# A change to a kernel

A Trainium2 kernel in raw Bass. Each change is traced through the code before it is run; then its result is given, and at the end why.

## The inputs

From the reference program:

~~~python
kernel_name = 'mk_audio_tower_d1_tok_audfeat512_r4_2a58a2'
~~~

The reference program's inputs, by name, type and shape:

~~~text
x: float32 [128, 750, 32]
L0_tok_W: float32 [512, 128]
L0_tok_b: float32 [128]
L0_attn_Wq: float32 [8, 128, 64]
L0_attn_Wk: float32 [8, 128, 64]
L0_attn_Wv: float32 [8, 128, 128]
L0_attn_Wlt: float32 [1024, 128]
L0_ffn_Wr: float32 [128, 8]
L0_ffn_br: float32 [8]
L0_ffn_W1: float32 [8, 128, 512]
L0_ffn_b1: float32 [8, 512]
L0_ffn_W2: float32 [8, 512, 128]
L0_ffn_b2: float32 [8, 128]
~~~

## The kernel

This version passes the check below. Parts that the changes do not touch are left out, as marked.

~~~python
from contextlib import ExitStack
import concourse.bass as bass
from concourse import mybir
ALU = mybir.AluOpType
ACT = mybir.ActivationFunctionType
F32 = mybir.dt.float32
F32R = mybir.dt.float32r
I32 = mybir.dt.int32
AX_X = mybir.AxisListType.X
P = 128
B, L, FEAT = 128, 750, 32
PATCH, STRIDE = 16, 8
S = (L - PATCH) // STRIDE + 1
D = 128
H, E = 8, 64
# ... lines 16 to 18 left out
T = B * S
ROW = STRIDE * FEAT
NROW = S + 1
KC = ROW // P
GB = 4
NG = B // GB
GT = GB * S
HH = H // 2
UN = 2 * GB
WARM = 4
LAG_T, LAG_TK, LAG_M, LAG_V = 2, 3, 4, 8
# ... lines 30 to 73 left out
assert 2 * T % TT == 0 and T % CT == 0 and GT <= 512 and HH * S == GT and H * S * D == S * H * D
def at_least(eng, sem, value):
    if isinstance(value, int) and value <= 0:
        return
    eng.wait_ge(sem, value)
def back(g, k, lag):
    k -= lag
    while k < 0:
        g, k = g - 1, k + UN
    return g, k
# ... lines 84 to 90 left out
def prepared(g, k):
    return UN * (g - 1) + k - 3 if isinstance(g, int) and g < WARM else -1
def head_of(n):
    return n // HH * HH + n % 2 * 2 + n % HH // 2
def exists(g):
    return not isinstance(g, int) or 0 <= g < NG
def build(nc, x, tok_w, tok_b, wq, wk, wv, wlt, wr, br, w1, b1, w2, b2, out):
# ... lines 98 to 102 left out
    ax_in = ax_dram.rearrange("(b f h i) -> b f h i", f=D, h=H, i=S)
    ax_rows = ax_dram.rearrange("(t c) -> t c", c=H * D)
    x_rows = x.rearrange("b l f -> b (l f)")
    with ExitStack() as ctx, nc.allow_non_contiguous_dma("biases once"):
        def sb(name, shape, dt=F32, stack=ctx):
            return stack.enter_context(nc.sbuf_tensor(name, shape, dt))
        def sem(name):
            return ctx.enter_context(nc.semaphore(name))
# ... lines 111 to 115 left out
        before, wrc = turnw[:, 0:P], turnw[:, D:LW]
# ... lines 117 to 146 left out
        w2s = sb("w2s", [P, NE, WB], F32R)
        w2raw, w2split = (t[:].rearrange("p e (c h d) -> p e c h d", c=FC, h=2) for t in (w2room, w2s))
        b2T = sb("b2T", [D, NE])
        wrs = sb("wrs", [D, NE])
        brs = sb("brs", [P, NE])
        before_r = sb("before_r", [P, P], F32R)
        ones_r = sb("ones_r", [P, P], F32R)
        power = sb("power", [P, GB])
        rank = sb("rank", [P, RT, NE])
        hidden = ExitStack()
        hid_h = sb("hid_h", [P, FC, TT], F32R, stack=hidden)
        hid_l = sb("hid_l", [P, FC, TT], F32R, stack=hidden)
        hidden.close()
        arow0 = sb("arow0", [P, RT, H * D])
        raw = arow0[:].rearrange("p r n -> p (r n)")
        hch0 = sb("hch0", [D, CT])
        first = ExitStack()
        tokw = sb("tokw", [P, 2 * KC, D], stack=first)
        tokb = sb("tokb", [D, 1], stack=first)
        wqk_h = sb("wqk_h", [D, H, 2 * E], F32R, stack=first)
        wqk_l = sb("wqk_l", [D, H, 2 * E], F32R, stack=first)
        wv_h = sb("wv_h", [D, H, D], F32R, stack=first)
        wv_l = sb("wv_l", [D, H, D], F32R, stack=first)
        w1last_b = sb("w1last_b", [P, NE // 2 * FF], stack=first)
        xin = sb("xin", [NROW, 2, GB, ROW], stack=first)
        xT = sb("xT", [P, KC, GB, NROW], stack=first)
        hT = sb("hT", [D, GT], stack=first)
        sixes = sb("sixes", [S, GB, 6], stack=first)
        moments = sb("moments", [S, GB, 2], stack=first)
        varA = sb("varA", [S, GB], stack=first)
        rstdA = sb("rstdA", [S, GB], stack=first)
        xcent = sb("xcent", [S, GB, D], stack=first)
# ... lines 179 to 186 stand in the diff
        expo = sb("expo", [S, 2, HH, S], stack=first)
# ... lines 188 to 199 stand in the diff
        w1last = (w1last_a, w1last_b[:])
        wv_raw = val[:].rearrange("d a b h i -> d (a b h i)")[:, 0:H * D].rearrange("d (h f) -> d h f", h=H)
        first.close()
        h1tok = sb("h1tok", [P, NT, D])
        padi = sb("padi", [1, NE], I32)
        whosei = sb("whosei", [1, TILES], I32)
        wherei = sb("wherei", [1, TILES], I32)
        fillers = sb("fillers", [1, 2, 2])
        real = sb("real", [1, 2, 2], I32)
        second = ExitStack()
        arow = [arow0, sb("arow1", [P, RT, H * D], stack=second)]
        hch = [hch0, sb("hch1", [D, CT], stack=second)]
        aT_h = sb("aT_h", [P, TURNS, CT], F32R, stack=second)
        aT_l = sb("aT_l", [P, TURNS, CT], F32R, stack=second)
        aT_f = sb("aT_f", [P, AC - HL, CT], stack=second)
        h1 = sb("h1", [D, 2, CT], stack=second)
        square = sb("square", [P, RT, D], stack=second)
        sb("behind_tiles", [P, 1072], stack=second)
        lgraw = sb("lgraw", [P, RT, NE + 1], stack=second)
        lean = lgraw[:, :, NE]
        varB = sb("varB", [P, RT], stack=second)
        rstdB = sb("rstdB", [P, 2, RT], stack=second)
        shift = sb("shift", [P, 2, RT], stack=second)
        lg = sb("lg", [P, RT, NE], stack=second)
        eq = sb("eq", [P, RT, NE], stack=second)
        key = sb("key", [P, RT, NE], stack=second)
        one = sb("one", [P, 2, RT, NE], stack=second)
        mask_line = sb("mask_line", [P, 2 * RT, NE], F32R, stack=second)
        mask = mask_line[:, RT - 1:2 * RT - 1]
        upto = sb("upto", [P, RT, NE], F32R, stack=second)
        place = sb("place", [P, RT, NE], stack=second)
        top = sb("top", [P, 12, RT], stack=second)
# ... lines 232 to 259 left out
        yT = sb("yT", [D, 2, TT], stack=third)
        ytok = sb("ytok", [P, 2, TR, D], stack=third)
        third.close()
        fourth = ExitStack()
        sb("tile_room", [P, 2 * W1B + WRING * WB + XRING * TR * ROWW + 6 * TT + 2 * TR * D], stack=fourth)
        yearly = sb("yearly", [P, 8, RT, D], stack=fourth)
        early = [room[:, s] for room, n in ((yearly, 8), (ylt, EARLY - 8)) for s in range(n)]
        low_in = early + [ywide[:, s] for s in range(NCH - EARLY)]
        high_in = [ywide[:, s] for s in range(NCH - EARLY, WIDE)]
        high_in += early[0:NCH - len(high_in)]
        fourth.close()
        bank = [ctx.enter_context(nc.psum_tensor(f"bank{i}", [P, 512], F32))[:] for i in (0, 1)]
        pair_ps = ctx.enter_context(nc.psum_tensor("pair_ps", [P, 1024], F32))
        bank += [pair_ps[:, 0:512], pair_ps[:, 512:1024]]
        bank += [ctx.enter_context(nc.psum_tensor(f"bank{i}", [P, 512], F32))[:] for i in (4, 5, 6, 7)]
        front_ps, probT_ps, mix_ps, val_ps = bank[0:2], bank[4:6], bank[6], bank[7]
        score_ps = pair_ps[0:S].rearrange("i (u n) -> i u n", u=2)[:, :, 0:GT].rearrange("i u (k t j) -> i u k t j", k=2, t=2)
        opening_x, opening_qk = ((front_ps[1], bank[2]), (bank[4], bank[5])), (front_ps[1], bank[2], bank[3], bank[4])
        turn_ps, proj_ps, count_ps = (bank[0], bank[1], bank[4], bank[7]), bank[6], bank[5]
        hl_ps = pair_ps[:].rearrange("p (a n) -> p a n", a=2)[:, :, 0:2 * LW].rearrange("p a (b w) -> p a b w", b=2)
        tok_ps = [hl_ps[:, r // 2, r % 2, 0:D] for r in range(RT)]
        xt_ps, hid_ps, y_ps, yt_ps = bank[0], (bank[1], bank[4], bank[7], bank[2]), (bank[6], bank[5]), bank[3]
        sum_ps = hid_ps
        ws_small, ws_tok, ws_qk, ws_v, ws_lt, ws_1 = (sem(n) for n in (
            "ws_small", "ws_tok", "ws_qk", "ws_v", "ws_lt", "ws_1"))
        ws_2 = [sem(f"ws_2_{e}") for e in range(NE)]
        cs = sem("cs")
        wqkh_kept, wqkl_kept = (sem(n) for n in ("wqkh_kept", "wqkl_kept"))
        split_v, split_lt, high_kept, low_kept, split_c = (sem(n) for n in (
            "split_v", "split_lt", "high_kept", "low_kept", "split_c"))
        ws_b1, ws_last, w1_based, ws_b2 = (sem(n) for n in ("ws_b1", "ws_last", "w1_based", "ws_b2"))
        x_in = [sem("x_in0"), sem("x_in1")]
        hp_kept = sem("hp_kept")
# ... lines 293 to 305 stand in the diff
        a_in = [sem(f"a_in{k}") for k in range(PIECES)]
        h_in = [sem("h_in0"), sem("h_in1")]
        aT_done, aTh_kept, aTl_kept, proj_done, h1_kept = (sem(n) for n in (
            "aT_done", "aTh_kept", "aTl_kept", "proj_done", "h1_kept"))
        wrc_done, wrc_kept, lean_kept, square_kept, var2_kept, rstd2_kept, shift_kept = (sem(n) for n in (
            "wrc_done", "wrc_kept", "lean_kept", "square_kept", "var2_kept", "rstd2_kept", "shift_kept"))
        route, mask_kept, gap_kept, gapexp_kept, count_done, posi_kept = (sem(n) for n in (
            "route", "mask_kept", "gap_kept", "gapexp_kept", "count_done", "posi_kept"))
        trow_kept, res_done, res_kept, goal_kept = (sem(n) for n in (
            "trow_kept", "res_done", "res_kept", "goal_kept"))
        scattered = [sem("scattered0"), sem("scattered1")]
        passed, padi_kept, table_set, ready_kept = (sem(n) for n in (
            "passed", "padi_kept", "table_set", "ready_kept"))
        table, pads_in, spares_in = (sem(n) for n in ("table", "pads_in", "spares_in"))
        tile_in = [sem(f"tile_in{i}") for i in range(XRING)]
        w1_in = [sem("w1_in0"), sem("w1_in1")]
        w2_in = [sem(f"w2_in{i}") for i in range(WRING)]
        xt_done, xh_kept, xl_kept = (sem(n) for n in ("xt_done", "xh_kept", "xl_kept"))
        hid_done, hidh_kept, hidl_kept, part_done = (sem(n) for n in ("hid_done", "hidh_kept", "hidl_kept", "part_done"))
        yT_kept, yt_done, ytok_kept = (sem(n) for n in ("yT_kept", "yt_done", "ytok_kept"))
        y_out = [sem("y_out0"), sem("y_out1")]
        low_landed = [sem(f"low_landed{i}") for i in range(-(-NCH // LOWS))]
# ... lines 328 to 336 stand in the diff
        def three(dst, wh, wl, vh, vl, start, stop):
            mm(dst, wh, vh, start=start, stop=False)
            mm(dst, wh, vl, start=False, stop=False)
            return mm(dst, wl, vh, start=False, stop=stop)
        def steps_first(eng, step):
            for g in range(WARM):
                for k in range(UN):
                    step(g, k, g // 2, g % 2)
            with eng.Fori(WARM // 2, NG // 2 - 1) as i:
                for q in (0, 1):
                    for k in range(UN):
                        step(2 * i + q, k, i, q)
            for g in (NG - 2, NG - 1):
                for k in range(UN):
                    step(g, k, NG // 2 - 1, g % 2)
            for k in range(LAG_V):
                step(NG, k, NG // 2, 0)
        def steps_second(eng, chunk):
            chunk(0, 0, 0, True)
            for n in range(NE // 2):
                chunk(2 * n + 1, n, 1, True)
                chunk(2 * n + 2, n + 1, 0, True)
            with eng.Fori(NE // 2, (NCH - 3) // 2) as i:
                chunk(2 * i + 1, i, 1, True)
                chunk(2 * i + 2, i + 1, 0, True)
            chunk(NCH - 2, (NCH - 3) // 2, 1, True)
            chunk(NCH - 1, (NCH - 1) // 2, 0, False)
        def tiles(eng, step):
            for n in range(UNROLLED):
                step(n, n // XRING, n % XRING)
            with eng.Fori(UNROLLED // XRING, (TILES - 2) // XRING) as i:
                for q in range(XRING):
# ... lines 369 to 393 left out
        def _(sp):
            def load_x(g, i, q):
                at_least(sp, xT_done, KC * (g - 1))
                if isinstance(g, int):
                    src = x_rows[g * GB:(g + 1) * GB, 0:NROW * ROW]
                else:
                    src = x_rows[bass.ds(g * GB, GB), 0:NROW * ROW]
                sp.dma_start(xin[:, q], src.rearrange("b (r c) -> r b c", c=ROW)).then_inc(x_in[q], 16)
            def store_h(g):
                at_least(sp, hp_kept, g + 1)
                n = GT // RT
# ... lines 405 to 424 left out
            def step(g, k, i, q):
# ... lines 426 to 430 left out
                if isinstance(g, int) and g == NG - 1 and k == 0:
                    sp.wait_ge(low_kept, NE)
                    for half in (0, 1):
                        sp.wait_ge(val_out[half], 16 * (CT // GT + 1))
                    load_a(0, 0, 0)
                gv, h = back(g, k, LAG_V)
                if h % HH == HH - 1 and exists(gv):
                    half = h // HH
                    at_least(sp, val_kept, H * gv + h + 1)
                    dst = ax_in[gv * GB:(gv + 1) * GB] if isinstance(gv, int) else ax_in[bass.ds(gv * GB, GB)]
                    sp.dma_start(dst[:, :, half * HH:(half + 1) * HH, :].rearrange("b f h i -> f b (h i)"),
# ... lines 442 to 546 left out
        def _(pool):
# ... lines 548 to 551 left out
                return count[0]
            const(pool.memset(ident[:], 0.0))
            const(pool.memset(average[:], 1.0 / D))
            const(pool.memset(center[:], -1.0 / D))
            const(pool.memset(power[:], -0.5))
            const(pool.memset(ones[:], 1.0))
            const(pool.memset(before[:], 1.0))
            pool.wait_ge(cs, count[0])
            const(pool.affine_select(out=ident[:], in_=ident[:], compare_op=ALU.not_equal, fill=1.0, base=0,
                                     pattern=[[-1, P]], channel_multiplier=1))
            const(pool.affine_select(out=center[:], in_=center[:], compare_op=ALU.not_equal, fill=1.0 - 1.0 / D,
                                     base=0, pattern=[[-1, P]], channel_multiplier=1))
            const(pool.affine_select(out=before[:], in_=before[:], compare_op=ALU.is_gt, fill=0.0, base=0,
                                     pattern=[[1, P]], channel_multiplier=-1))
            assert count[0] == 9
            for e in range(NE):
                const(pool.memset(rank[:, :, e:e + 1], float(NE - e)))
            def low_w(src, high, low, n):
                pool.wait_ge(high_kept, n + 1)
                nc.gpsimd.tensor_tensor(low, src, high.bitcast(F32), ALU.subtract).then_inc(low_kept, 1)
            def scale_prob(g, k):
                n = UN * g + k
                at_least(pool, inv_kept, UN // 2 * g + k // 2 + 1)
                at_least(pool, exp_kept, UN // 2 * g + k // 2 + 1)
                at_least(pool, probT_done, n - 1)
                nc.gpsimd.tensor_tensor(prob[:, k % 2], expo[:, k % 2],
                                        inv[:, k % 2].unsqueeze(2).to_broadcast([S, HH, S]), ALU.mult).then_inc(prob_kept, 1)
            def root(g):
                at_least(pool, var_kept, g + 1)
                at_least(pool, xtok_kept, g)
                nc.gpsimd.tensor_tensor(rstdA[:], varA[:], power[0:S, :], ALU.pow).then_inc(rstd_kept, 1)
            def scale_xtok(g):
# ... lines 584 to 606 stand in the diff
                    scale_xtok(g + 1)
                if k == 1 and exists(g + 1):
                    turn_round(g + 1)
# ... lines 610 to 618 stand in the diff
                    pool.dma_start(raw, w1.rearrange("e d f -> d e f")).then_inc(ws_1, 16)
                if isinstance(g, int) and g == 0 and k in (4, 5):
                    half = k - 4
                    pool.dma_start(w1last[half].rearrange("p (e f) -> p e f", e=NE // 2),
                                   w1[NE // 2 * half:NE // 2 * (half + 1), D - 1, :].partition_broadcast(P)
                                   ).then_inc(ws_last, 16)
                if isinstance(g, int) and g == 1 and k == 0:
                    pool.wait_ge(ws_1, 16)
                    pool.dma_start(raw[D - 1:D, :], b1.rearrange("(o e) f -> o (e f)", o=1)).then_inc(ws_b1, 16)
                j = prepared(g, k)
                if j >= 0 and j % 2 == 0 and j // 2 < NE:
                    e = j // 2
                    if e == 0:
                        pool.wait_ge(ws_b1, 16)
                        pool.wait_ge(ws_last, 32)
                    at = slice(e * FF, (e + 1) * FF)
                    base_at = e % (NE // 2) * FF
                    nc.gpsimd.tensor_tensor(raw[0:D - 1, at], raw[0:D - 1, at],
                                            w1last[e // (NE // 2)][0:D - 1, base_at:base_at + FF], ALU.subtract).then_inc(w1_based, 1)
                if j >= 3 and j % 2 == 1 and (j - 3) // 2 < NE:
                    e = (j - 3) // 2
                    low_w(raw[:, e * FF:(e + 1) * FF], w1s[:, e, 0:FF], w1s[:, e, FF:W1B], e)
            steps_first(pool, step)
            first_part_computed(pool)
            pool.dma_start(b2T[:], b2.rearrange("e d -> d e")).then_inc(ws_b2, 16)
            first_part_over(pool)
            laid = [0]
            def lay(ins):
                laid[0] += 1
                ins.then_inc(goal_kept, 1)
                pool.wait_ge(goal_kept, laid[0])
            lay(pool.iota(base[:], pattern=[[ROOM, NE]], base=0, channel_multiplier=0,
# ... lines 651 to 730 left out
        def _(act):
            A = nc.scalar.activation
# ... lines 733 to 736 left out
            def keep_xT(g, c, room=front_ps[1]):
                at_least(act, xT_done, KC * g + c + 1)
                at_least(act, h_done, g)
                A(xT[:, c], room[:, 0:GB * NROW].rearrange("p (b r) -> p b r", b=GB), ACT.Copy).then_inc(xT_kept, 1)
            def keep_h(g):
                at_least(act, h_done, g + 1)
                at_least(act, htok_done, g)
                at_least(act, hp_kept, g)
                A(hT[:], front_ps[0][:, 0:GT], ACT.Identity, bias=tokb[:]).then_inc(h_kept, 1)
            def keep_xnh(g, q):
                at_least(act, xn_done, g + 1)
                at_least(act, qk_done, H * g)
                at_least(act, xnl_kept, g)
                A(xn_h[:], front_ps[0][:, 0:GT], ACT.Copy).then_inc(xnh_kept, 1)
            def keep_qk(g, h, room=front_ps[1]):
                at_least(act, qk_done, H * g + h + 1)
                at_least(act, score_done, UN * (g - 1) + (h // HH + 1) * GB)
                A(qk[:, h], room[:, 0:GT], ACT.Copy).then_inc(qk_kept, 1)
            def keep_qks(g, k, when):
                if k in when and exists(g + when[k] // H):
                    keep_qk(g + when[k] // H, when[k] % H)
            A(total[:, 0], ones[0:S, 0:HH], ACT.Copy)
            for c in range(KC):
                keep_xT(0, c, opening_x[0][c])
            act.wait_ge(ws_small, 16)
            keep_h(0)
            act.dma_start(wrs[:], wr).then_inc(ws_small, 16)
            act.dma_start(brs[:], br.partition_broadcast(P)).then_inc(ws_small, 16)
            act.dma_start(raw[:, 2 * H * E:2 * H * E + AC * D], wlt.rearrange("(c p) d -> p c d", p=P)).then_inc(ws_lt, 16)
            for c in range(KC):
                keep_xT(1, c, opening_x[1][c])
            keep_xnh(0, 0)
            for h in range(HH):
                keep_qk(0, h, opening_qk[h])
            def step(g, k, i, q):
                gt, kt = back(g, k, LAG_TK)
                if exists(gt):
# ... lines 774 to 781 stand in the diff
                gm, km = back(g, k, LAG_M)
                if exists(gm):
                    n = UN * gm + km
                    half, b = km // GB, km % GB
                    at_least(act, mix_done, n + 1)
                    at_least(act, val_done, H * gm + HH * half - HH)
                    A(mix_h[:, half * HH:(half + 1) * HH, b, :],
                      mix_ps[:, 0:GT].rearrange("d (h i) -> d h i", h=HH), ACT.Copy).then_inc(mixh_kept, 1)
                keep_qks(g, k, QK_MID)
                if exists(g) and k % 2 == 0:
                    pair = UN // 2 * g + k // 2
                    at_least(act, cent_kept, pair + 1)
                    at_least(act, prob_kept, 2 * pair)
                    A(expo[:], cent[:], ACT.Exp, scale=1.0 / E).then_inc(exp_kept, 1)
                gv, h = back(g, k, LAG_V)
                if exists(gv):
                    a = H * gv + h
                    half = h // HH
                    at_least(act, val_done, a + 1)
                    if h % HH == 0:
                        at_least(act, val_out[half], 16 * gv)
                    A(val[:, half, :, head_of(h) % HH, :], val_ps[:, 0:GT].rearrange("f (b i) -> f b i", b=GB),
                      ACT.Copy).then_inc(val_kept, 1)
                keep_qks(g, k, QK_THEN)
                if k == 0 and exists(g + 1):
                    keep_h(g + 1)
                if k in (3, 4) and exists(g + 2):
                    keep_xT(g + 2, k - 3)
                j = prepared(g, k)
                if j >= 1 and j % 2 == 1 and (j - 1) // 2 < NE:
                    e = (j - 1) // 2
                    act.wait_ge(w1_based, e + 1)
                    A(w1s[:, e, 0:FF], raw[:, e * FF:(e + 1) * FF], ACT.Copy).then_inc(high_kept, 1)
            steps_first(act, step)
            first_part_computed(act)
            def keep_aTh(c, j):
# ... lines 818 to 821 left out
                A(dst, turn_ps[j % TURNS][:], ACT.Copy).then_inc(aTh_kept, 1)
            def keep_logits(c):
# ... lines 824 to 826 left out
                A(lgraw[:].rearrange("p (a b) e -> p a b e", a=2), hl_ps[:, :, :, D:LW], ACT.Copy).then_inc(lean_kept, 1)
            def keep_squares(c, q, half):
                at_least(act, lean_kept, c + 1)
                at_least(act, rstd2_kept, c)
                for r in range(RT // 2 * half, RT // 2 * (half + 1)):
                    ins = A(square[:, r], tok_ps[r], ACT.Square, scale=D ** -0.5, bias=lean[:, r:r + 1],
                            accum_out=varB[:, r:r + 1])
                ins.then_inc(square_kept, 1)
            def keep_trow(c, q, half):
# ... lines 836 to 838 left out
                for r in range(RT // 2 * half, RT // 2 * (half + 1)):
                    ins = A(trow[:, q, :, r, 0:D - 1], tok_ps[r][:, 0:D - 1].unsqueeze(1).to_broadcast([P, 2, D - 1]),
                            ACT.Identity, scale=rstdB[:, q, r:r + 1], bias=shift[:, q, r:r + 1])
                ins.then_inc(trow_kept, 1)
            def keep_res(c, q):
# ... lines 844 to 847 left out
                A(dst.rearrange("p (a b) d -> p a b d", a=2), hl_ps[:, :, :, 0:D], ACT.Copy).then_inc(res_kept, 1)
            def keep_gapexp(c):
                at_least(act, gap_kept, c + 1)
                A(top[:, 3], top[:, 2], ACT.Exp).then_inc(gapexp_kept, 1)
            def keep_x(n, q):
# ... lines 853 to 855 left out
                A(x_h[:, q % 2, 0:w], xt_ps[:, 0:w], ACT.Copy).then_inc(xh_kept, 1)
            def keep_hid(n, f):
# ... lines 858 to 860 left out
                A(hid_h[:, f, 0:w], hid_ps[f][:, 0:w], ACT.Relu).then_inc(hidh_kept, 1)
            for j in range(AC):
                keep_aTh(0, j)
            def chunk(c, i, q, more):
                for j in range(AC):
# ... lines 866 to 885 left out
                    if isinstance(c, int) and 1 <= c <= NE and j == 0:
                        act.wait_ge(ws_2[c - 1], 16)
                        A(w2split[:, c - 1, :, 0], w2raw[:, c - 1, :, 1], ACT.Copy).then_inc(high_kept, 1)
            steps_second(act, chunk)
            def keep_yT(m, b, e):
# ... lines 891 to 894 left out
                A(yT[:, b % 2, 0:w], y_ps[b % 2][:, 0:w], ACT.Identity, bias=bias).then_inc(yT_kept, 1)
# ... lines 896 to 920 left out
            def send(c):
                if c in BY_TENSOR:
                    n = BY_TENSOR.index(c)
                    act.wait_ge(pe_sum, n + 1)
                    A(h1tok[:, c * RT:(c + 1) * RT].rearrange("p r d -> p (r d)"), sum_ps[n % TBANKS][:], ACT.Copy
# ... lines 926 to 935 left out
        def _(dve):
            V = nc.vector
            dve.wait_ge(cs, 9)
            def split_qk(j):
# ... lines 940 to 943 left out
                V.tensor_tensor(wqk_l[:, j:H:2], src, wqk_h[:, j:H:2].bitcast(F32), ALU.subtract).then_inc(wqkl_kept, 1)
            def keep_sixes(g):
                at_least(dve, htok_done, g + 1)
                for b in range(GB):
                    ins = V.bn_stats(sixes[:, b], front_ps[0][0:S, b * D:(b + 1) * D])
                ins.then_inc(sixes_kept, 1)
            def keep_moments(g):
                for b in range(GB):
# ... lines 952 to 957 left out
            def keep_xcent(g):
                dve.wait_ge(moments_kept, g + 1)
                at_least(dve, xtok_kept, g)
                V.tensor_tensor(xcent[:], front_ps[0][0:S, :].rearrange("t (b d) -> t b d", b=GB),
                                moments[:, :, 0:1].to_broadcast([S, GB, D]), ALU.subtract).then_inc(xcent_kept, 1)
            def keep_xnl(g):
                at_least(dve, xnh_kept, g + 1)
                at_least(dve, qk_done, H * g)
                V.tensor_tensor(xn_l[:], front_ps[0][:, 0:GT], xn_h[:].bitcast(F32), ALU.subtract).then_inc(xnl_kept, 1)
# ... lines 967 to 974 left out
            def split_rest(k):
# ... lines 976 to 980 left out
                if k == 1:
                    dve.wait_ge(ws_lt, 16)
                    V.tensor_copy(wlt_h[:], lt).then_inc(split_lt, 1)
                if k == 2:
                    dve.wait_ge(split_lt, 1)
                    V.tensor_tensor(wlt_l[:], lt, wlt_h[:].bitcast(F32), ALU.subtract).then_inc(split_lt, 1)
                    V.tensor_copy(wlt_f[:], lt[:, HL:AC]).then_inc(split_lt, 1)
                if k == 3:
                    dve.wait_ge(ws_v, 16)
                    V.tensor_copy(wv_h[:], wv_raw).then_inc(split_v, 1)
                if k == 4:
                    dve.wait_ge(split_v, 1)
                    V.tensor_tensor(wv_l[:], wv_raw, wv_h[:].bitcast(F32), ALU.subtract).then_inc(split_v, 1)
            def step(g, k, i, q):
                pair = UN // 2 * g + k // 2
                if exists(g) and k % 2 == 0:
                    if k == 2 and exists(g + 1):
                        at_least(dve, sixes_kept, g + 2)
                    at_least(dve, score_done, 2 * (pair + 1))
                    V.tensor_reduce(peak[:], score_ps, AX_X, ALU.max).then_inc(peak_kept, 1)
                if k == 2 and exists(g + 1):
                    keep_moments(g + 1)
                if exists(g) and k % 2 == 0:
                    at_least(dve, peak_kept, pair + 1)
                    at_least(dve, exp_kept, pair)
                    V.tensor_tensor(cent[:].rearrange("i k (u t) j -> i u k t j", u=2), score_ps,
                                    peak[:].unsqueeze(4).to_broadcast([S, 2, 2, 2, S]), ALU.subtract).then_inc(cent_kept, 1)
                if exists(g) and k % 2 == 1:
                    at_least(dve, exp_kept, pair + 1)
                    V.tensor_reduce(total[:], expo[:], AX_X, ALU.add).then_inc(total_kept, 1)
                    at_least(dve, total_kept, pair + 1)
                    at_least(dve, prob_kept, 2 * pair)
# ... lines 1013 to 1024 stand in the diff
                    half, b = km // GB, km % GB
                    at_least(dve, mixh_kept, n + 1)
                    V.tensor_tensor(mix_l[:, half * HH:(half + 1) * HH, b, :],
                                    mix_ps[:, 0:GT].rearrange("d (h i) -> d h i", h=HH),
                                    mix_h[:, half * HH:(half + 1) * HH, b, :].bitcast(F32),
                                    ALU.subtract).then_inc(mixl_kept, 1)
                if k == 1 and exists(g + 1):
                    keep_sixes(g + 1)
                if k == 2 and exists(g + 1):
                    keep_xcent(g + 1)
                if k == 4 and exists(g + 1):
                    keep_xnl(g + 1)
                if isinstance(g, int) and g == 0:
                    split_rest(k)
            steps_first(dve, step)
            first_part_computed(dve)
            def keep_aTl(c, j):
                at_least(dve, aTh_kept, AC * c + j + 1)
                at_least(dve, proj_done, AC * c + j - TURNS + 1)
                V.tensor_tensor(aT_l[:, j % TURNS], turn_ps[j % TURNS][:], aT_h[:, j % TURNS].bitcast(F32),
                                ALU.subtract).then_inc(aTl_kept, 1)
            def keep_h1(c, i, q):
                at_least(dve, proj_done, AC * (c + 1))
                if isinstance(c, int):
                    dve.wait_ge(h_in[q], 16 * (c // 2 + 1))
                else:
                    dve.wait_ge(h_in[q], 8 * (c - q + 2))
                at_least(dve, res_done, c - 1)
                V.tensor_tensor(h1[:, q], proj_ps[:], hch[q][:], ALU.add).then_inc(h1_kept, 1)
            def keep_var2(c):
                at_least(dve, square_kept, 2 * c + 2)
                at_least(dve, rstd2_kept, c)
# ... lines 1057 to 1089 left out
            def chosen(c):
# ... lines 1091 to 1093 left out
                V.tensor_tensor(top[:, 2], top[:, 1], top[:, 0], ALU.subtract).then_inc(gap_kept, 1)
# ... lines 1095 to 1139 left out
            def rows_so_far():
                nxt(V.tensor_tensor(held[:], base[0:1], ebase[0:1], ALU.subtract))
# ... lines 1142 to 1152 left out
            def low_x(n, q):
                at_least(dve, xh_kept, n + 1)
                w = P * rows_of_tile(n)
                V.tensor_tensor(x_l[:, q % 2, 0:w], xt_ps[:, 0:w], x_h[:, q % 2, 0:w].bitcast(F32), ALU.subtract
                                ).then_inc(xl_kept, 1)
            def low_hid(n, f):
                at_least(dve, hidh_kept, FC * n + f + 1)
                w = P * rows_of_tile(n)
                V.scalar_tensor_tensor(hid_l[:, f, 0:w], hid_ps[f][:, 0:w], 0.0, hid_h[:, f, 0:w].bitcast(F32),
                                       ALU.max, ALU.subtract).then_inc(hidl_kept, 1)
            CHOSEN = 16
            def chunk(c, i, q, more):
# ... lines 1165 to 1168 left out
                for j in range(AC):
# ... lines 1170 to 1180 left out
                    if isinstance(c, int) and 1 <= c <= NE and j == 2:
                        dve.wait_ge(high_kept, NE + c)
                        V.tensor_tensor(w2split[:, c - 1, :, 1], w2raw[:, c - 1, :, 1], w2split[:, c - 1, :, 0].bitcast(F32),
                                        ALU.subtract).then_inc(low_kept, 1)
# ... lines 1185 to 1218 left out
            def count_units():
                then(V.tensor_tensor(held[:], base[0:1], ebase[0:1], ALU.subtract))
# ... lines 1221 to 1232 left out
                then(V.tensor_tensor(jump[:], seg_start[:, 1:SEGS + 1], seg_start[:, 0:SEGS], ALU.subtract))
                then(V.scalar_tensor_tensor(jump[:], len_line[:, SEGS:2 * SEGS], -float(HT), jump[:], ALU.mult, ALU.add))
            def share_units():
                paired, total = seg_end[:, NE - 1:NE], seg_end[:, SEGS - 1:SEGS]
                then(V.tensor_tensor(odd[:], total, paired, ALU.subtract))
# ... lines 1238 to 1240 left out
                then(V.scalar_tensor_tensor(whole[:], paired, 0.5, split[:], ALU.mult, ALU.subtract))
# ... lines 1242 to 1244 left out
            def units_of_halves():
                mine = unit[:, 1:PAIRED:2]
                n, o = behind[:, 0:HALVES], over[:, 0:HALVES]
                then(V.tensor_tensor(n, half_no[:], one_of(odd_by_half[:], HALVES), ALU.subtract))
                then(V.scalar_tensor_tensor(o, n, 0.0, one_of(odd_from[:], HALVES), ALU.is_lt, ALU.mult))
                then(V.tensor_tensor(mine, n, o, ALU.add))
                then(V.tensor_tensor(n, n, one_of(broken[:], HALVES), ALU.subtract))
                then(V.scalar_tensor_tensor(o, n, 0.0, one_of(spare_from[:], HALVES), ALU.is_ge, ALU.mult))
                then(V.tensor_tensor(mine, mine, o, ALU.add))
            def units_of_fulls():
                then(V.tensor_tensor(behind[:], full_no[:], one_of(whole[:], FULLS), ALU.subtract))
# ... lines 1256 to 1329 left out
        def _(pe):
            pe.wait_ge(cs, 9)
            def turn_x(g, c, i, q, room=front_ps[1], opening=False):
# ... lines 1333 to 1338 left out
                for b in range(GB):
# ... lines 1340 to 1342 left out
            def embed(g, piece):
                c, late = piece // 2, piece % 2
                at_least(pe, xT_kept, KC * g + c + 1)
                if piece == 0:
                    at_least(pe, xnh_kept, g)
                    at_least(pe, xnl_kept, g)
                ins = mm(front_ps[0][:, 0:GT], tokw[:, late * KC + c], xT[:, c, :, late:late + S],
# ... lines 1350 to 1352 left out
            def turn_first(g):
                at_least(pe, h_kept, g + 1)
                for b in range(GB):
                    ins = nc.tensor.transpose(front_ps[0][0:S, b * D:(b + 1) * D], hT[:, b * S:(b + 1) * S], ident[:])
                ins.then_inc(htok_done, 1)
            def turn_xn(g):
                at_least(pe, xtok_kept, g + 1)
                for b in range(GB):
                    ins = nc.tensor.transpose(front_ps[0][:, b * S:(b + 1) * S], xtok[:, b], ident[0:S, 0:S])
                ins.then_inc(xn_done, 1)
            def project_qk(g, h, room=front_ps[1], opening=False):
                if not opening:
                    at_least(pe, qk_kept, H * g + h)
                if h == 0:
                    at_least(pe, xnh_kept, g + 1)
                    at_least(pe, xnl_kept, g + 1)
                    if exists(g + 1) and (not isinstance(g, int) or g > 0):
                        at_least(pe, xT_kept, KC * (g + 2))
                three(room[:, 0:GT], wqk_h[:, h], wqk_l[:, h], xn_h[:], xn_l[:],
# ... lines 1372 to 1375 left out
            for c in range(KC):
                turn_x(0, c, 0, 0, opening_x[0][c], True)
            pe.wait_ge(ws_tok, 16)
            for piece in range(2 * KC):
                embed(0, piece)
            turn_first(0)
            for c in range(KC):
                turn_x(1, c, 0, 1, opening_x[1][c], True)
            turn_xn(0)
            pe.wait_ge(wqkl_kept, 2)
            pe.wait_ge(xT_kept, 2 * KC)
            for h in range(HH):
                project_qk(0, h, opening_qk[h], True)
            for piece in (0, 1):
                embed(1, piece)
            def step(g, k, i, q):
                if exists(g) and k % 2 == 0:
                    half = k // GB
                    at_least(pe, qk_kept, H * g + (half + 1) * HH)
                    at_least(pe, cent_kept, UN // 2 * g + k // 2)
                    for n in range(4):
                        nk, t = n // 2, n % 2
                        at = slice((k + nk) % GB * S, ((k + nk) % GB + 1) * S)
                        for u in (0, 1):
                            queries, keys = (qk[u * E:(u + 1) * E, half * HH + 2 * t + side, at] for side in (0, 1))
                            ins = mm(score_ps[:, u, nk, t], keys, queries, start=True, stop=True)
                            if n == 3:
                                ins.then_inc(score_done, 1)
                if k == 4 and exists(g + 1):
                    turn_xn(g + 1)
                project_qks(g, k, QK_FIRST)
                gm, km = back(g, k, LAG_M)
# ... lines 1408 to 1418 stand in the diff
                if k == 1 and exists(g + 1):
                    turn_first(g + 1)
                gt, kt = back(g, k, LAG_T)
# ... lines 1422 to 1428 stand in the diff
                gv, h = back(g, k, LAG_V)
                if exists(gv):
                    if isinstance(gv, int) and gv == 0 and h == 0:
                        pe.wait_ge(split_v, 2)
                    at_least(pe, mixl_kept, UN * gv + (h // HH + 1) * GB)
                    at_least(pe, val_kept, H * gv + h)
                    three(val_ps[:, 0:GT], wv_h[:, head_of(h)], wv_l[:, head_of(h)], mix_h[:, h], mix_l[:, h], True, True).then_inc(val_done, 1)
                if k == 0 and exists(g + 1):
                    embed(g + 1, 3)
                project_qks(g, k, QK_THEN)
                if k == 3 and exists(g + 2):
                    turn_x(g + 2, 0, i + 1, q)
                if k == 4 and exists(g + 2):
                    turn_x(g + 2, 1, i + 1, q)
                if k in (5, 6) and exists(g + 2):
                    embed(g + 2, k - 5)
            steps_first(pe, step)
            first_part_computed(pe)
            pe.wait_ge(split_lt, 3)
            pe.wait_ge(split_c, 2)
            def turn_a(c, j, q):
                m = AC * c + j
                if j % (AC // PIECES) == 0:
                    pe.wait_ge(a_in[j // (AC // PIECES)], 16 * (c + 1))
                if j >= TURNS:
                    at_least(pe, aTl_kept, HL * c + j - TURNS + 1)
                elif j + TURNS < HL:
                    at_least(pe, aTl_kept, HL * (c - 1) + j + TURNS + 1)
                else:
                    at_least(pe, aTh_kept, m - TURNS + 1)
                for r in range(RT):
                    ins = nc.tensor.transpose(turn_ps[j % TURNS][:, r * P:(r + 1) * P], arow[q][:, r, j * P:(j + 1) * P], ident[:])
                ins.then_inc(aT_done, 1)
            def project(c, j):
# ... lines 1463 to 1466 left out
                if j >= HL:
                    mm(proj_ps[:], wlt_f[:, j - HL], aT_f[:, j - HL], start=False, stop=j == AC - 1).then_inc(proj_done, 1)
                    return
                at_least(pe, aTl_kept, HL * c + j + 1)
                three(proj_ps[:], wlt_h[:, j], wlt_l[:, j], aT_h[:, j % TURNS], aT_l[:, j % TURNS],
                      j == 0, False).then_inc(proj_done, 1)
            def turn_h(c, q):
# ... lines 1474 to 1476 left out
                for r in range(RT):
                    ins = mm(hl_ps[:, r // 2, r % 2], h1[:, q, r * P:(r + 1) * P], turnw[:], start=True, stop=True)
                ins.then_inc(res_done, 1)
            def count(c):
                at_least(pe, mask_kept, c + 1)
                mm(count_ps[:, 64:64 + (RT + 1) * NE], before_r[:], mask_line[:, RT - 1:2 * RT].rearrange("p r e -> p (r e)"),
                   start=True, stop=False)
                ins = mm(count_ps[:, 64 + NE:64 + (RT + 1) * NE], ones_r[:], upto[:].rearrange("p r e -> p (r e)"),
# ... lines 1485 to 1492 left out
            def first_layer(n, i, q, f):
# ... lines 1494 to 1502 left out
                three(hid_ps[f][:, 0:w], high, low, x_h[:, b, 0:w], x_l[:, b, 0:w], True, True).then_inc(hid_done, 1)
            mm(count_ps[:, 0:NE], center[:], wrs[:], start=True, stop=True).then_inc(wrc_done, 1)
# ... lines 1505 to 1531 left out
            def second_layer(n, i, q, f):
# ... lines 1533 to 1541 left out
                three(y_ps[b][:, 0:w], high, low, hid_h[:, f, 0:w], hid_l[:, f, 0:w], f == 0, f == FC - 1).then_inc(part_done, 1)
# ... lines 1543 to 1579 left out
            def add_low(n, c):
                if n >= TBANKS:
                    pe.wait_ge(pe_sum_kept, n - TBANKS + 1)
                mm(sum_ps[n % TBANKS][:], ident[:], h1tok[:, c * RT:(c + 1) * RT].rearrange("p r d -> p (r d)"),
                   start=True, stop=False)
                pe.wait_ge(low_landed[c // LOWS], landed_with(c, LOWS))
                mm(sum_ps[n % TBANKS][:], ident[:], low_in[c].rearrange("p r d -> p (r d)"), start=False, stop=False
                   ).then_inc(pe_low, 1)
            def add_high(n, c):
                pe.wait_ge(high_landed[c // HIGHS], landed_with(c, HIGHS))
                mm(sum_ps[n % TBANKS][:], ident[:], high_in[c].rearrange("p r d -> p (r d)"), start=False, stop=True
# ... lines 1591 to 1600 left out
def kernel(**inputs):
# ... lines 1602 to 1614 left out
    return r.results[0]["out_0_dram"].reshape(B, S, D)
~~~

## The check

Each version is built for the chip and then run in the instruction-level simulator with its race detector on. The run must end, and the outputs must be finite and agree with the reference within bounds. A version can fail by a data race, a semaphore race, a deadlock, NaN or inf, wrong values, a read of memory that it has not written, or a refusal by the build. The simulator fills memory that was never written with NaN and refuses most reads of bytes that still belong to an earlier tile. The race detector takes semaphore waits and drains, with what follows from them, as order. Queue order serves between TensorE's matmuls and transposes, except in the row-tile case below; on another engine it does not order a compute instruction's write after an earlier compute instruction's read, whatever the distance. It also counts as data races, when nothing orders them, two engines on one PSUM bank and 32-partition quadrant, reads included; two matmuls from different row tiles of one tiling mode into one bank and quadrant; and two Pool instructions in which different Q7 cores both read or both write the same 16 partitions, the cores being counted from each operand's start partition. A wait on an engine's compute instruction covers its earlier compute instructions. Most reads of SBUF or PSUM bytes last written under another tensor's name are refused, padding included.

## Change 1, to the kernel above

~~~diff
--- before.py
+++ after.py
@@ -179,8 +179,7 @@
         xtok = sb("xtok", [S, GB, D], stack=first)
         xn_h = sb("xn_h", [D, GT], F32R, stack=first)
         xn_l = sb("xn_l", [D, GT], F32R, stack=first)
-        xtok_h = sb("xtok_h", [S, 2, GB, D], F32R, stack=first)
-        xtok_l = sb("xtok_l", [S, 2, GB, D], F32R, stack=first)
+        xtok_m = sb("xtok_m", [S, 2, GB, D], stack=first)
         qk = sb("qk", [2 * E, H, GT], stack=first)
         peak = sb("peak", [S, 2, 2, 2], stack=first)
         cent = sb("cent", [S, 2, HH, S], stack=first)
@@ -188,12 +187,11 @@
         total = sb("total", [S, 2, HH], stack=first)
         inv = sb("inv", [S, 2, HH], stack=first)
         prob = sb("prob", [S, 2, HH, S], stack=first)
-        probT_h = sb("probT_h", [S, 2, HH, S], F32R, stack=first)
-        probT_l = sb("probT_l", [S, 2, HH, S], F32R, stack=first)
+        probT = sb("probT", [S, 2, HH, S], stack=first)
         mix_room = w2s[:].rearrange("p e n -> p (e n)")
         mix_h, mix_l = (mix_room[:, j * H * GT:(j + 1) * H * GT].rearrange("d (h b i) -> d h b i", h=H, b=GB)
                         for j in (0, 1))
-        sb("clear", [D, 2992], stack=first)
+        sb("clear", [D, 4752], stack=first)
         val = sb("val", [D, 2, GB, HH, S], stack=first)
         hP = sb("hP", [D, RT, GT // RT], stack=first)
         w1last_a = w2room[:].rearrange("p e n -> p (e n)")[:, 2 * H * GT:2 * H * GT + NE // 2 * FF]
@@ -293,13 +291,12 @@
         xT_done, xT_kept, h_done, h_kept, h_out = (sem(n) for n in ("xT_done", "xT_kept", "h_done", "h_kept", "h_out"))
         htok_done, sixes_kept, moments_kept, var_kept, xcent_kept, rstd_kept, xtok_kept = (sem(n) for n in (
             "htok_done", "sixes_kept", "moments_kept", "var_kept", "xcent_kept", "rstd_kept", "xtok_kept"))
-        xnh_kept, xnl_kept, xn_done, xtokh_kept, xtokl_kept = (sem(n) for n in (
-            "xnh_kept", "xnl_kept", "xn_done", "xtokh_kept", "xtokl_kept"))
+        xnh_kept, xnl_kept, xn_done, xtokm_kept = (sem(n) for n in (
+            "xnh_kept", "xnl_kept", "xn_done", "xtokm_kept"))
         qk_done, qk_kept = sem("qk_done"), sem("qk_kept")
         score_done, peak_kept, cent_kept, exp_kept, total_kept, inv_kept = (sem(n) for n in (
             "score_done", "peak_kept", "cent_kept", "exp_kept", "total_kept", "inv_kept"))
-        prob_kept, probT_done, probTh_kept, probTl_kept = (sem(n) for n in (
-            "prob_kept", "probT_done", "probTh_kept", "probTl_kept"))
+        prob_kept, probT_done, probT_kept = (sem(n) for n in ("prob_kept", "probT_done", "probT_kept"))
         mix_done, mixh_kept, mixl_kept, val_done, val_kept = (sem(n) for n in (
             "mix_done", "mixh_kept", "mixl_kept", "val_done", "val_kept"))
         val_out = [sem("val_out0"), sem("val_out1")]
@@ -328,9 +325,9 @@
         high_landed = [sem(f"high_landed{i}") for i in range(-(-NCH // HIGHS))]
         dve_low, dve_sum, pe_low, pe_sum, pe_sum_kept, real_kept, out_sent = (sem(n) for n in (
             "dve_low", "dve_sum", "pe_low", "pe_sum", "pe_sum_kept", "real_kept", "out_sent"))
-        QK_FIRST = {6: 9, 7: 11}
-        QK_MID = {2: 5, 3: 7, 5: 8}
-        QK_THEN = {1: 4, 2: 6, 6: 10}
+        QK_FIRST = {1: 4, 3: 7, 5: 8, 6: 9, 7: 11}
+        QK_MID = {2: 5}
+        QK_THEN = {2: 6, 6: 10}
         NR = 25
         block = ctx.enter_context(nc.Block())
         mm = nc.tensor.matmul
@@ -584,23 +581,19 @@
                 at_least(pool, xcent_kept, g + 1)
                 at_least(pool, rstd_kept, g + 1)
                 at_least(pool, xn_done, g)
-                at_least(pool, xtokl_kept, g)
+                at_least(pool, xtokm_kept, g)
                 nc.gpsimd.tensor_tensor(xtok[:], xcent[:], rstdA[:].unsqueeze(2).to_broadcast([S, GB, D]),
                                         ALU.mult).then_inc(xtok_kept, 1)
-            def high_xtok(g, q):
+            def copy_xtok(g, q):
                 pool_waits((xtok_kept, g + 1), (mix_done, UN * (g - 1)))
-                nc.gpsimd.tensor_copy(xtok_h[:, q], xtok[:]).then_inc(xtokh_kept, 1)
-            def low_xtok(g, q):
-                at_least(pool, xtokh_kept, g + 1)
-                nc.gpsimd.tensor_tensor(xtok_l[:, q], xtok[:], xtok_h[:, q].bitcast(F32), ALU.subtract).then_inc(xtokl_kept, 1)
+                nc.gpsimd.tensor_copy(xtok_m[:, q], xtok[:]).then_inc(xtokm_kept, 1)
             def turn_round(g):
                 pool_waits((h_kept, g + 1), (h_out, 16 * g))
                 nc.gpsimd.tensor_copy(hP[:], hT[:].rearrange("d (t r) -> d r t", r=RT)).then_inc(hp_kept, 1)
             turn_round(0)
             root(0)
             scale_xtok(0)
-            high_xtok(0, 0)
-            low_xtok(0, 0)
+            copy_xtok(0, 0)
             def step(g, k, i, q):
                 if k == 2 and exists(g + 1):
                     root(g + 1)
@@ -610,9 +603,7 @@
                 if exists(g):
                     scale_prob(g, k)
                 if k == 5 and exists(g + 1):
-                    high_xtok(g + 1, 1 - q)
-                if k == 6 and exists(g + 1):
-                    low_xtok(g + 1, 1 - q)
+                    copy_xtok(g + 1, 1 - q)
                 if isinstance(g, int) and g == 0 and k == 3:
                     pool.wait_ge(wqkl_kept, 2)
                     pool.wait_ge(split_lt, 3)
@@ -774,8 +765,8 @@
                     n = UN * gt + kt
                     at_least(act, probT_done, n + 1)
                     at_least(act, mix_done, n - 1)
-                    A(probT_h[:, kt % 2], probT_ps[kt % 2][0:S, 0:GT].rearrange("j (h i) -> j h i", h=HH),
-                      ACT.Copy).then_inc(probTh_kept, 1)
+                    A(probT[:, kt % 2], probT_ps[kt % 2][0:S, 0:GT].rearrange("j (h i) -> j h i", h=HH),
+                      ACT.Copy).then_inc(probT_kept, 1)
                 if k == 4 and exists(g + 1):
                     keep_xnh(g + 1, 1 - q)
                 keep_qks(g, k, QK_FIRST)
@@ -1013,12 +1004,6 @@
                     V.reciprocal(inv[:], total[:]).then_inc(inv_kept, 1)
                 if k == 2 and exists(g + 1):
                     keep_var(g + 1)
-                gt, kt = back(g, k, LAG_TK)
-                if exists(gt):
-                    n = UN * gt + kt
-                    at_least(dve, probTh_kept, n + 1)
-                    V.tensor_tensor(probT_l[:, kt % 2], probT_ps[kt % 2][0:S, 0:GT].rearrange("j (h i) -> j h i", h=HH),
-                                    probT_h[:, kt % 2].bitcast(F32), ALU.subtract).then_inc(probTl_kept, 1)
                 gm, km = back(g, k, LAG_M)
                 if exists(gm):
                     n = UN * gm + km
@@ -1408,11 +1393,10 @@
                 if exists(gm):
                     n = UN * gm + km
                     qm = q if k >= LAG_M else 1 - q
-                    at_least(pe, probTl_kept, n + 1)
-                    at_least(pe, xtokl_kept, gm + 1)
+                    at_least(pe, probT_kept, n + 1)
+                    at_least(pe, xtokm_kept, gm + 1)
                     at_least(pe, mixl_kept, n)
-                    three(mix_ps[:, 0:GT], xtok_h[:, qm, km % GB], xtok_l[:, qm, km % GB],
-                          probT_h[:, km % 2], probT_l[:, km % 2], True, True).then_inc(mix_done, 1)
+                    mm(mix_ps[:, 0:GT], xtok_m[:, qm, km % GB], probT[:, km % 2], start=True, stop=True).then_inc(mix_done, 1)
                 project_qks(g, k, QK_MID)
                 if k == 0 and exists(g + 1):
                     embed(g + 1, 2)
@@ -1422,7 +1406,7 @@
                 if exists(gt):
                     n = UN * gt + kt
                     at_least(pe, prob_kept, n + 1)
-                    at_least(pe, probTl_kept, n - 1)
+                    at_least(pe, probT_kept, n - 1)
                     for m in range(HH):
                         ins = nc.tensor.transpose(probT_ps[kt % 2][0:S, m * S:(m + 1) * S], prob[:, kt % 2, m], ident[0:S, 0:S])
                     ins.then_inc(probT_done, 1)
~~~

### Trace

1. The diff, in order.
 - SBUF: `xtok_h` and `xtok_l` (F32R) become one F32 `xtok_m`; `probT_h` and `probT_l` become F32 `probT`; `clear` goes from 2992 to 4752 words.
 - Semaphores: `xtokh_kept`/`xtokl_kept` become `xtokm_kept`; `probTh_kept`/`probTl_kept` become `probT_kept`.
 - `QK_FIRST`, `QK_MID` and `QK_THEN` are redistributed (ACT and PE, bank 1, `qk`).
 - Pool: `scale_xtok` waits on `xtokm_kept`; `copy_xtok` replaces `high_xtok` and `low_xtok`, at k=5.
 - ACT: writes `probT`, increments `probT_kept`.
 - DVE: the `probT_l` subtraction goes (banks 4, 5).
 - PE: the mix is one F32 matmul into bank 6; the probability transpose waits on `probT_kept`.

2. Space. S = 734//8+1 = 92, GT = 368. Each xtok half took 2·4·128·4 = 4096 B per partition, so 4096 B are freed. Each probT half took 2·4·92·4 = 2944 B, so 2944 B are freed. Together that is 7040 B. `clear` grows by 1760 words, also 7040 B. `val` and everything after it keep their addresses exactly. From `qk` through `prob` the tensors move down 4096 B, still above `xtok` and below `val`, inside the stretch that the second stack may reuse only after the first part. The bodies of `first_part_computed` are left out. Its release likely does not name the removed semaphores, since the diff does not touch it.

3. Is the new matmul legal? `xtok_m[:, qm, km % GB]` is [92,128] and `probT[:, km % 2]` is [92,4,92], so 368 columns go into `mix_ps[:, 0:GT]`. That is 1472 B, inside one 2 KiB bank. Both operands are F32, as in `embed` and in the score matmuls. `start=True, stop=True` begins a fresh group, so no stale written-bits are added to. Precision is not below that of the three-term split.

4. Pool and `xtok_m`. `copy_xtok(0, 0)` writes slot 0 after `xtok_kept` 1. At (g,5), `copy_xtok(g + 1, 1 - q)` waits `mix_done` ≥ 8g. The slot's last reader is group g-1, whose last mix is the 8g-th. For g+1 = 2 that is 8, exactly groups 0's eight mixes. The reader waits `xtokm_kept` ≥ gm+1 and uses `qm`, the parity of gm. Can `scale_xtok` overwrite `xtok` under the copy? It waits `xtokm_kept` ≥ g, so copies 0..g-1 have completed; `turn_xn` reads are covered by `xn_done`. The copy itself waits `xtok_kept` g+1, a semaphore wait between the Pool instructions. All operands start at partition 0. No hazard remains here.

5. `probT` and banks 4, 5. PE transposes unit n after `probT_kept` ≥ n-1, so ACT has read unit n-2 from the same bank. ACT copies unit n after `probT_done` n+1 and writes slot n%2 after `mix_done` ≥ n-1, meaning mix n-2 has finished. Mix n waits `probT_kept` n+1. For n=0 and 1 the reuse waits are non-positive and the slots are fresh. For n=2, the transpose needs 1 and the write needs 1. For the last n=8·NG-1 the formulas are the same. The opening use of bank 4 by `opening_qk[3]` is read by ACT before `qk_kept` 4, which the first score matmul awaits; the first transpose follows it through cent, exp and prob. In `steps_first` DVE no longer touches these banks.

6. Which orderings went with the DVE block? The wait on `probTh_kept` kept DVE behind ACT, and `probTl_kept` kept PE behind DVE. Question: did some other reuse lean on them? 
 - `mix_l` waits `mixh_kept` n+1, and ACT had waited `val_done` before writing the half, which covers PE reads of `mix_l`.
 - Bank 6 is rewritten after `mixl_kept` ≥ n.
 - Scores wait `cent_kept`; `turn_xn` overwrites bank 0 after `xtok_kept`, which follows `xcent_kept`, and DVE's statistics precede that.
 - `expo` is overwritten after `prob_kept` 2·pair, which follows `inv_kept` and hence the sum; `inv` is rewritten after `prob_kept`.
 
 Each reuse has its own chain.

7. The QK order. Reading by k, FIRST then MID then THEN: 4 (k=1), 5 and 6 (k=2), 7 (k=3), 8 (k=5), 9 and 10 (k=6), 11 (k=7). The sequence stays ascending, so the count `qk_kept` ≥ H·g+h matches. Bank 1 is shared with `turn_x` at the ends of k=3 and k=4. Index 7 still precedes both and 8 still follows both, so the sequence of tenants is unchanged. The waits inside `turn_x` and the body of `project_qks` are left out. Index 8 is h=0 of g+1 and waits `xT_kept` KC·(g+3), hence ACT's two reads of bank 1, in the middle groups.

8. Do the earlier positions lock the engines? 
 - PE (g,5) FIRST now stands before that step's mix. It needs `xnl_kept` g+2 from the end of DVE (g,4) and `xT_kept` from the end of ACT (g,4). DVE (g,4) needs scores of PE (g,4), `mixh_kept` from ACT (g,4), and `xnh_kept`. ACT (g,4) needs transpose 1 (PE (g,3)), mix 0, val and `turn_x`, all of PE (g,4), and `prob_kept` through Pool (g,3). Nothing there needs PE (g,5). 
 - PE (g,3) FIRST, index 7, needs index 6 from ACT (g,2) THEN. Before it ACT needs `cent` from DVE (g,2) and `prob_kept` through (g,1), with scores, mix and val of PE (g,2). All are behind PE (g,3). 
 - PE (g,1) FIRST needs only `qk_kept` 8g+4; ACT (g,1) FIRST then reads it. 
 - PE (g,2) THEN needs index 5 from ACT MID, which stands behind the mix of PE (g,2), already issued.
 
 At g=0, k=1, `qk_kept` is 4 from the opening, so index 4 starts.

9. `qk` reuse. Index 4 of g waits `score_done` 8(g-1)+8 = 8g, all scores of g-1. Index 8 waits 8g+4, scores at k=0 and 2 of g. Consumers: score (g,4) needs 8g+8, reached at ACT (g,3); score (g+1,0) needs 8(g+1)+4, reached with index 11 at ACT (g,7). `keep_xnh(g+1)` waits `qk_done` 8(g+1), reached at PE (g,3). At NG-1 the `exists` guard on ACT drops 8 to 11; the PE guard is left out.

10. The riskiest new access is ACT's write of a `probT` slot under the mix reading it, closed by `at_least(act, mix_done, n - 1)`; next is the move of index 8 before the mix, closed by the dependency walk of step 8. No fault was met in the printed lines, and the space balances to the byte. The forecast is a pass, with some doubt left for the omitted waits.

Verdict before the run: it passes the check (chance of passing: 90 in 100).

### Result

The version passed the check. It also gave the right result on a Trainium2 chip.

## Why change 1 passed

A near version failed with a data race:

~~~text
RaceCondition: Single-core race (core 0)
WRITE(aT_f) without proper synchronization with prior op READ(val) that updates val_out0 to 512, but this WRITE only waited on val_out0 >= 496. The prior op is SDMA packets on HWDGE queue of SP (qSPDynamicHW) engines 0,1,2,3,4,5,6,7,8,9,10,11,12,13,14,15 (#133 on engine 0).
Prior Instruction I-195 :  SP DMACopy wait:S[val_kept]>=252 out=[dt.float32@ax_scratch_set+11681792:[[736, 128], [94208, 4], [1, 368]]] in=[dt.float32@val_set:[[2944, 128], [368, 4], [1, 368]]] queue=qSPDynamicHW mode=Copy oob_is_err=True cce_op=AluOpType.bypass single_packet=False ant_dge_precooked=True  update:S[val_out0]+=16
[cut]
~~~

From that version to this one:

~~~diff
--- before.py
+++ after.py
@@ -192,5 +192,5 @@
         mix_h, mix_l = (mix_room[:, j * H * GT:(j + 1) * H * GT].rearrange("d (h b i) -> d h b i", h=H, b=GB)
                         for j in (0, 1))
-        sb("clear", [D, 2992], stack=first)
+        sb("clear", [D, 4752], stack=first)
         val = sb("val", [D, 2, GB, HH, S], stack=first)
         hP = sb("hP", [D, RT, GT // RT], stack=first)
~~~

The easiest place to break was the address of `val`. The merged tensors free 4096 + 2944 = 7040 B per partition in front of it. `sb("clear", [D, 4752], stack=first)` adds 1760 words, also 7040 B, so `val` stays where the passing kernel had it.

The near version differs only in `sb("clear", [D, 2992], stack=first)`, so its `val` sits 7040 B lower. Its message reports a write of `aT_f`, a second-stack tensor, against a read of `val`. The read is the SP store I-195: `val_kept` ≥ 252 = 8·31 + 4 is half 0 of the last group, and its completion raises `val_out0` to 512. The writer had waited only for 496 = 16·31, which matches ACT's `at_least(act, val_out[half], 16 * gv)` at gv = 31. The writer is therefore likely ACT's `keep_aTh`; the message does not name its engine and the lines for its destination are left out.

The deciding rule is the message's: a write over bytes that a DMA still reads needs proper synchronization with that DMA, such as a wait for its full increment. The Trainium skill (DMA: Bandwidth & Descriptors) likewise says only the full increment shows that a DMA's data has landed. Here the early second-stage write lacks that wait, and the padding keeps it off `val`.

The trace in hindsight. The forecast was right. Step 2 decided it: 4096 + 2944 = 7040 B freed, 1760 words added, `val` unmoved. Step 2 did not say why the address matters: the last store of `val` can still be reading when second-stage writes begin, as the near run shows. Step 10 ranked the `probT` slot as the riskiest access, and the near run points to the padding instead. Step 2's remark that the moved tensors lie where the second stack "may reuse only after the first part" rested on the left-out `first_part_computed`; steps 7 and 9 left `project_qks` and the waits in `turn_x` open. The pass settles those doubts for the simulator, and the chip run gave the right result.

To carry over. When tensors shrink in front of a padding tensor in a stack whose space a later stage reuses, check in bytes that the padding grows by as much, and which DMA may still be reading the tensor behind it when the later stage first writes.
